# A change to a kernel

A Trainium2 kernel in raw Bass. Each change is traced through the code before it is run; then its result is given, and at the end why.

## The inputs

From the reference program:

~~~python
kernel_name = 'mk_decoder_postln_d2_seqx_r4_f9eee0'
~~~

The reference program's inputs, by name, type and shape:

~~~text
x: float32 [8, 256, 256]
ctx_1024: float32 [8, 256, 256]
_lenS2: int32 [8]
mask_Bx1x1xS2_if1: int32 [8, 1, 1, 256]
L0_attn_proj_q: float32 [8, 256, 128]
L0_attn_proj_k: float32 [256, 128]
L0_attn_proj_v: float32 [256, 128]
L0_attn_proj_o: float32 [8, 256, 128]
L0_xattn_W: float32 [256, 256]
L0_xattn_b: float32 [256]
L0_ffn_ln1_w: float32 [256]
L0_ffn_ln2_w: float32 [256]
L0_ffn_wq: float32 [256, 256]
L0_ffn_wk: float32 [256, 256]
L0_ffn_wv: float32 [256, 256]
L0_ffn_wo: float32 [256, 256]
L0_ffn_gate_w: float32 [8, 256]
L0_ffn_w1: float32 [8, 512, 256]
L0_ffn_w2: float32 [8, 256, 512]
L0_ffn_w3: float32 [8, 512, 256]
L1_attn_a: float32 [256]
L1_attn_b: float32 [256]
L1_attn_w_out: float32 [256, 256]
L1_attn_b_out: float32 [256]
L1_xattn_Wv: float32 [256, 256]
L1_xattn_bv: float32 [256]
L1_xattn_Wk: float32 [256, 256]
L1_xattn_bk: float32 [256]
L1_xattn_Wq: float32 [256, 256]
L1_xattn_bq: float32 [256]
L1_xattn_Wo: float32 [256, 256]
L1_xattn_bo: float32 [256]
L1_ffn_Wr: float32 [256, 8]
L1_ffn_br: float32 [8]
L1_ffn_W1: float32 [8, 256, 1024]
L1_ffn_b1: float32 [8, 1024]
L1_ffn_W2: float32 [8, 1024, 256]
L1_ffn_b2: float32 [8, 256]
~~~

## The kernel

This version passes the check below. Parts that the changes do not touch are left out, as marked.

~~~python
from contextlib import ExitStack
import concourse.bass as bass
from concourse import mybir
F32 = mybir.dt.float32
I32 = mybir.dt.int32
U32 = mybir.dt.uint32
ALU = mybir.AluOpType
ACT = mybir.ActivationFunctionType
AX = mybir.AxisListType
P = 128
B = 8
S = 256
D = 256
T2 = S // P
D2 = D // P
H0 = 8
HM = 16
HD = D // HM
E = 8
F0 = 512
FT0 = F0 // P
F1 = 1024
FT1 = F1 // P
TOK = B * S
REG = TOK + P
SLOTS = 2 * TOK // P + E
EPS = 1e-5
NEG0 = -1e13
NEG1 = -1e20
U_A = H0 + 1 + HM
U_C = HM
SQ0 = float(D) ** 0.5
SQM = float(HD) ** 0.5
BIG = 3e38
def build(nc, A, out):
    with ExitStack() as ctx:
        def sb(name, shape, dt=F32):
            return ctx.enter_context(nc.sbuf_tensor("s_" + name, shape, dt))
        def sem(name):
            return ctx.enter_context(nc.semaphore(name))
        rows_d = nc.dram_tensor("rows_by_expert", [E * REG, D], F32, kind="Internal").ap()
        y_d = nc.dram_tensor("expert_out", [SLOTS * P, D], F32, kind="Internal").ap()
        hx_d = nc.dram_tensor("residual", [B, P, T2 * D], F32, kind="Internal").ap()
        bank = [ctx.enter_context(nc.psum_tensor(f"bank{i}", [P, 2, 256], F32)) for i in range(8)]
        sc_ps = bank[0:2]
        pt_ps = bank[2:4]
        W_BANK = (bank[4], bank[7])
        F_BANK = (bank[5], bank[6])
# ... lines 49 to 74 left out
        half = sb("half", [P, T2])
# ... lines 76 to 91 left out
        def act_tile(name):
            return sb(name, [P, 2, 256])
# ... lines 94 to 96 left out
        QT = sb("QT", [P, H0, S])
        OT = sb("OT", [P, H0, S])
        KT = sb("KT", [P, S])
        V = sb("V", [P, T2, P])
        probs = [act_tile(f"probs{i}") for i in range(3)]
        probsT = [act_tile(f"probsT{i}") for i in range(2)]
        cW = act_tile("cW")
        r = act_tile("r")
        x1 = act_tile("x1")
        xb = act_tile("xb")
# ... lines 107 to 120 left out
        rr0 = sb("rr0", [P, 3, T2])
# ... lines 122 to 136 left out
        def expert_of(c):
            return last_expert if isinstance(c, int) and c == B - 1 else (W1s, W2s, b1s[:], b2s[:])
# ... lines 139 to 141 left out
            def __init__(self, name):
                self.st = sb(name + "_st", [P, T2, 6])
                self.mv = sb(name + "_mv", [P, T2, 2])
                self.ve = sb(name + "_ve", [P, T2])
                self.rstd = sb(name + "_rstd", [P, T2])
                self.stats, self.mean, self.var, self.root = (
                    sem(name + s) for s in ("_stats", "_mean", "_var", "_root"))
        nA, nC, nF = Norm("na"), Norm("nc"), Norm("nf")
# ... lines 150 to 169 left out
        tiles = sb("tiles", [P, E])
# ... lines 171 to 182 left out
        slot_r = sb("slot_r", [P, SLOTS], I32)
        zero = cW[:, 0, :]
        gidx = sb("gidx", [P, 4], U32)
        yk = [cW, mask0]
        yf = sb("yf", [P, B * T2 * 2])
        ymul = sb("ymul", [P, B * T2, 2, E])
# ... lines 189 to 201 left out
        rF, xF = wqm, wkm
        const_in = sem("const_in")
        w0_in = sem("w0_in")
        wA_in = sem("wA_in")
        wM_in = sem("wM_in")
        wC_in = sem("wC_in")
        consts = sem("consts")
        cv = sem("cv")
        xT_in = sem("xT_in")
        x_in = sem("x_in")
        cT_in = sem("cT_in")
        w_filled = [sem("w_filled0"), sem("w_filled1")]
        w_copied = [sem("w_copied0"), sem("w_copied1")]
        f_filled = [sem("f_filled0"), sem("f_filled1")]
        f_copied = [sem("f_copied0"), sem("f_copied1")]
        scores = sem("scores")
        smax = sem("smax")
        expd = sem("expd")
        sums_inv = sem("sums_inv")
        normed = sem("normed")
        turned = sem("turned")
        turned_sb = sem("turned_sb")
        x1_ok = sem("x1_ok")
        x2_ok = sem("x2_ok")
        route_pos = sem("route_pos")
        n1_ok = sem("n1_ok")
        xb_ok = sem("xb_ok")
        len_ok = sem("len_ok")
        mask_ok = sem("mask_ok")
        inv_m = sem("inv_m")
        hx_ok = sem("hx_ok")
# ... lines 233 to 273 left out
        def need(eng, s, n):
            if isinstance(n, int) and n <= 0:
                return
            eng.wait_ge(s, n)
        def apart(eng):
            eng.nop(nofuse=True)
        class Work:
            def __init__(self, banks, filled, copied, per, base):
                self.banks, self.filled, self.copied, self.per, self.base = banks, filled, copied, per, base
            def ps(self, i):
                return self.banks[i % 2]
            def n(self, b, i):
                return b * self.per[i % 2] + (self.base[i % 2] + i // 2)
            def free(self, eng, b, i):
                need(eng, self.copied[i % 2], self.n(b, i))
            def full(self, eng, b, i):
                need(eng, self.filled[i % 2], self.n(b, i) + 1)
            def out(self, eng, b, i):
                need(eng, self.copied[i % 2], self.n(b, i) + 1)
            def fill(self, ins, i):
                ins.then_inc(self.filled[i % 2], 1)
            def copy(self, ins, i):
                ins.then_inc(self.copied[i % 2], 1)
        (ATTN0, X1T, XATT, N1T, QM, KM, VM) = range(8, 15)
        HEADS0 = 15
        WA = Work(W_BANK, w_filled, w_copied, (12, 11), (0, 0))
        CTXW = 5
        (OMT, PROJ, N2T, LOGIT, RANK) = range(6, 11)
        F_FIRST = Work(F_BANK, f_filled, f_copied, (6, 5), (0, 0))
        F_NEXT = Work(F_BANK, f_filled, f_copied, (6, 5), (-3, -2))
        F_LAST = Work(F_BANK, f_filled, f_copied, (6, 5), (-6, -5))
        def FA(b):
            return F_NEXT if not isinstance(b, int) or 0 < b < B else F_FIRST if b == 0 else F_LAST
        (O1T, PROJ1, X3T, SSM, X5T, ROUTE, X4T, DOWN, K1, Q1, V1) = (1, 3, 5, 7, 8, 9, 10, 11, 12, 13, 14)
        UP = (0, 2, 4, 6)
        UP_AT = (0, 1, 3, 4)
        HEADS1 = 0
        WC = Work(W_BANK, w_filled, w_copied, (4, 4), (12 * B, 11 * B))
        BEGIN = (X3T, SSM, X4T, K1, Q1, V1)
        FIRST = (K1, V1, X3T, SSM, X4T, Q1)
        END = (O1T, PROJ1, X5T, ROUTE)
        EXPERT = (*UP, DOWN)
        class Bodies(Work):
            def n(self, b, i):
                if not isinstance(b, int):
                    return b * self.per[i % 2] + (self.n(2, i) - 2 * self.per[i % 2])
                done = [(-1, j) for j in FIRST]
                done += [(c, j) for c in range(B + 2) for j in range(15)
                        if (j in BEGIN and c + 1 < B) or (j in END and 0 <= c - 1 < B) or (j in EXPERT and c >= 2)]
                return self.base[i % 2] + sum(1 for u in done[:done.index((b, i))] if u[1] % 2 == i % 2)
        FC = Bodies(F_BANK, f_filled, f_copied, (8, 7), (6 * B, 5 * B))
        U0 = U_A * B
        block = ctx.enter_context(nc.Block())
        @block.sync
        def _(sp):
# ... lines 329 to 343 left out
            def residual_out(b):
                sp.wait_ge(hx_ok, b + 1)
                sp.dma_start(hx_d[bass.ds(b, 1)].rearrange("e p n -> p (e n)"),
                             xb[:].rearrange("p a b -> p (a b)")).then_inc(hx_out, 16)
            def loads(b, first, last):
                if not last:
# ... lines 350 to 373 left out
            def cT_load(b):
                sp.dma_start(cT[:], A["cT"][bass.ds(b, 1)].rearrange("e p a n -> p (e a) n")).then_inc(cT_in, 16)
# ... lines 376 to 379 left out
            def slot_load(t, p, first):
                s = 2 * t + p
                if not first:
                    sp.wait_ge(b_x, s - 1)
                apart(sp)
                row = sp.value_load(slot_r[0:1, bass.ds(s, 1)], min_val=0, max_val=E * REG - P)
                sp.dma_start(xg[p], rows_d[bass.ds(row, P)]).then_inc(xg_in[p], 16)
            def slot_store(t, p):
                s = 2 * t + p
                sp.wait_ge(b_ys, s + 1)
                sp.dma_start(y_d[bass.ds(s * P, P)], yo[p]).then_inc(y_out[p], 16)
# ... lines 391 to 406 left out
            def x_load(b):
                sp.dma_start(x[:], hx_d[bass.ds(b, 1)].rearrange("e p n -> p (e n)")).then_inc(hx_in, 16)
            def mask_load(b):
                sp.dma_start(mask_i[:], A["mask"][bass.ds(b, 1)].rearrange("b n -> (b n)").partition_broadcast(P)).then_inc(mi_in, 16)
# ... lines 411 to 424 left out
            def store_c(b):
                sp.wait_ge(f_out, b + 1)
                sp.dma_start(out[bass.ds(b, 1)].rearrange("e (a p) n -> p (e a) n", p=P), xF[:]).then_inc(out_done, 16)
            def body(b, load, expert, store):
                if load:
                    sp.wait_ge(comb, b + 2)
# ... lines 431 to 452 left out
        def _(g):
            g.memset(ident[:], 0.0).then_inc(cv, 1)
            g.memset(upper[:], 1.0).then_inc(cv, 1)
            g.memset(ones[:], 1.0).then_inc(consts, 1)
            g.memset(half[:], -0.5).then_inc(consts, 1)
            g.memset(run[:], 0.0).then_inc(consts, 1)
            g.wait_ge(cv, 2)
# ... lines 460 to 474 left out
            def root(n, k):
                g.wait_ge(n.var, k)
                g.tensor_tensor(n.rstd[:], n.ve[:], half[:], ALU.pow).then_inc(n.root, 1)
            pc = sb("pc", [P, 1])
            qn = sb("qn", [P, T2])
            def end(b):
                FA(b).out(g, b, PROJ)
                g.wait_ge(x2_ok, b)
                g.tensor_tensor(xb[:], h[:], x2[:], ALU.add).then_inc(hx_ok, 1)
                root(nA, 4 * b)
                g.wait_ge(pos_ok, b)
                apart(g)
                for t in range(T2):
                    for k in range(2):
                        j = 2 * t + k
                        g.indirect_dma_start(rows_d, bass.IndirectOffsetOnAxis(ap=posu[:, j:j + 1], axis=0),
                                             n2[:, t, :], None).then_inc(scattered, 16)
            def layer0(b, first):
                g.tensor_copy(pc[:], lens[:, bass.ds(b, 1)]).then_inc(len_ok, 1)
                g.wait_ge(len_ok, 2 * b + 2)
                apart(g)
                g.tensor_scalar(qn[:], qi[:], pc[:, 0:1], NEG0 * SQ0, ALU.is_ge, ALU.mult).then_inc(len_ok, 1)
                g.wait_ge(len_ok, 2 * b + 3)
                apart(g)
# ... lines 499 to 521 left out
            def gather(b):
                need(g, comb, b)
                need(g, yk_in, 64 * b)
                g.tensor_copy(gidx[:], yu_all[:, bass.ds(b, 1), :].rearrange("p b n -> p (b n)")).then_inc(gi, 1)
                g.wait_ge(gi, b + 1)
                apart(g)
                for t in range(T2):
                    for k in range(2):
                        j = 2 * t + k
                        g.indirect_dma_start(yk[k][:, t, :], None, y_d,
                                             bass.IndirectOffsetOnAxis(ap=gidx[:, j:j + 1], axis=0)).then_inc(yk_in, 16)
            def body(b, begin, end, more, expert):
                if expert:
                    ffn_part(b - 2)
# ... lines 536 to 554 left out
            def ffn_part(b):
                g.wait_ge(ex_in, 64 * (b + 1))
                g.wait_ge(x5_ok, b + 1)
                need(g, f_out, b)
                for t in range(T2):
                    ins = g.tensor_tensor(rF[:, t, :], x5[:, t, :], expert_of(b)[3], ALU.add)
                ins.then_inc(f_r, 1)
# ... lines 562 to 577 left out
        def _(a):
            def exps(src, dst, bias, scale, acc, nm):
                a.wait_ge(smax, nm)
                for t in range(T2):
                    ins = a.activation(dst[:, t, :], src[:, t, :], ACT.Exp, bias=bias[:, t:t + 1], scale=scale,
                                       accum_out=acc(t))
                ins.then_inc(expd, 1)
            def copy_f(b, i):
                FA(b).full(a, b, i)
                ps = FA(b).ps(i)
                if i > 0:
                    ins = a.activation(QT[:, 2 * i - 2:2 * i, :], ps[:], ACT.Copy)
                else:
                    a.activation(KT[:], ps[:, 0, :], ACT.Copy)
                    ins = a.activation(V[:], ps[:, 1, :].rearrange("p (t n) -> p t n", t=2), ACT.Copy)
                FA(b).copy(ins, i)
            def four_heads(W, b, i0, i, OTq):
                if i >= 6 and i % 4 == 2:
                    g = (i - 6) // 4
                    if g >= 2:
                        W.full(a, b, i0 + 2 * g - 3)
                    copy_half(W, b, i0 + 2 * g, OTq[:, g % 2, :])
            def copy_half(W, b, i, dst):
                W.full(a, b, i)
                W.copy(a.activation(dst, W.ps(i)[:, 0, :], ACT.Copy), i)
            def copy_w(W, b, i, dst):
                W.full(a, b, i)
                W.copy(a.activation(dst, W.ps(i)[:], ACT.Copy), i)
# ... lines 606 to 608 left out
            def end(b, i):
                if i == 0:
                    copy_w(FA(b), b, OMT, tT[:])
                if i == 6:
                    copy_w(FA(b), b, N2T, nT[:])
            def end_exp(b):
                a.wait_ge(dl_ok, b)
                a.activation(el[:], dl[:], ACT.Exp).then_inc(el_ok, 1)
            def layer0(b, first, last):
                for i in range(H0 + 3):
# ... lines 619 to 624 left out
                    if 2 <= i < H0 + 2:
                        k = i - 2
                        a.wait_ge(turned, U_A * b + (k + 1))
                        a.activation(probsT[k % 2][:], pt_ps[k % 2][:], ACT.Copy).then_inc(turned_sb, 1)
                    if i >= 3:
                        j = i - 3
# ... lines 631 to 674 left out
            def slot_x(s, p, first):
                a.wait_ge(b_x, s + 1)
                if not first:
                    a.wait_ge(b_h, s - 1)
                a.activation(xgT[p], bank[p][:, 0, :].rearrange("p (t n) -> p t n", t=2), ACT.Copy).then_inc(b_xs, 1)
            def slot_gate(s, p, first):
                a.wait_ge(b_h, s + 1)
                if not first:
                    a.wait_ge(b_hid, s - 1)
                a.activation(gate[p], bank[2 + 2 * p][:].rearrange("p a b -> p (a b)"), ACT.Silu).then_inc(b_gate, 1)
            def slot_out(s, p, first):
                a.wait_ge(b_t, s + 1)
                if not first:
                    need(a, b_y, s - 1)
                a.activation(hidT[p], bank[6][:].rearrange("p a (c n) -> p (a c) n", n=P), ACT.Copy).then_inc(b_ts, 1)
            def slots(t, first=False, last=False):
                for p in range(2):
                    s = 2 * t + p
                    slot_gate(s, p, first)
                    if not (last and p == 1):
                        slot_x(s + 1, 1 - p, first and p == 0)
                    slot_out(s, p, first)
# ... lines 697 to 702 left out
            def ffn_up(b, i):
                FC.full(a, b, UP[i])
                if i == 0:
                    a.wait_ge(ex_in, 64 * (b - 1))
                for j in range(2):
                    f = 2 * i + j
                    ins = a.activation(hF[:, f, :], FC.ps(UP[i])[:, j, :], ACT.Relu, bias=expert_of(b - 2)[2][:, f:f + 1])
                FC.copy(ins, UP[i])
            def keys(b):
                FC.full(a, b, K1)
                for t in range(D2):
                    a.activation(kFe[:, t, :], FC.ps(K1)[:, t, :], ACT.Identity, bias=bke[:, t:t + 1],
                                 scale=even[:, 0:1])
                    ins = a.activation(kFo[:, t, :], FC.ps(K1)[:, t, :], ACT.Identity, bias=bko[:, t:t + 1],
                                       scale=odd[:, 0:1])
                FC.copy(ins, K1)
            def between(b, i, begin, end, expert):
                if expert and i in UP_AT:
                    ffn_up(b, UP_AT.index(i))
                if end:
                    if i == 0:
                        copy_w(FC, b, O1T, oT)
                    if i == 6:
                        FC.full(a, b, X5T)
                        for t in range(D2):
                            ins = a.activation(x5T[:, t, :], FC.ps(X5T)[:, t, :], ACT.Copy, accum_out=msum[:, t:t + 1])
                        FC.copy(ins, X5T)
                if begin:
                    if i == 3:
                        FC.full(a, b, X3T)
                        for t in range(D2):
                            ins = a.activation(x3T[:, t, :], FC.ps(X3T)[:, t, :], ACT.Copy, scale=bvec[:, t:t + 1])
                        FC.copy(ins, X3T)
                    if i == 9:
                        copy_w(FC, b, X4T, x4T[:])
                    if i == 16:
                        keys(b)
                    if i == 17:
                        FC.full(a, b, Q1)
                        for t in range(D2):
                            ins = a.activation(qF[:, t, :], FC.ps(Q1)[:, t, :], ACT.Identity, bias=bq1[:, t:t + 1])
                        FC.copy(ins, Q1)
            def body(b, begin, heads, end, expert):
                for i in range(HM + 3):
                    if heads and i < HM:
                        u = U_C * b + (U0 + i)
                        exps(probs[i % 3], probs[i % 3], nmax[:, i % 4], -1.0, lambda t: rsm[:, t, i:i + 1], u + 1)
                    if heads:
                        four_heads(WC, b, HEADS1, i, OTq1)
                    between(b, i, begin, end, expert)
            a.wait_ge(consts, 16)
            keys(-1)
# ... lines 755 to 764 left out
        def _(pe):
            def mm(o, l, rh, k, n):
                return pe.matmul(o, l, rh, start=(k == 0), stop=(k == n - 1))
            def proj(b, i):
                FA(b).free(pe, b, i)
                ps = FA(b).ps(i)
                if i > 0:
                    for j in range(2):
                        hh = 2 * i - 2 + j
                        for t in range(D2):
                            ins = mm(ps[:, j, :], wq0[:, t, hh * P:(hh + 1) * P], xT[:, t, :], t, D2)
                else:
                    for t in range(D2):
                        mm(ps[:, 0, :], wk0[:, t, :], xT[:, t, :], t, D2)
                    for m in range(T2):
                        for t in range(D2):
                            ins = mm(ps[:, 1, m * P:(m + 1) * P], xT[:, t, m * P:(m + 1) * P], wv0[:, t, :], t, D2)
                FA(b).fill(ins, i)
            def turn(W, b, i, src):
                W.free(pe, b, i)
                for t in range(T2):
                    for d in range(D2):
                        ins = pe.transpose(W.ps(i)[:, d, t * P:(t + 1) * P], src[:, t, d * P:(d + 1) * P], ident[:])
                W.fill(ins, i)
            def lin(W, b, i, lT, rh, n=D):
                W.free(pe, b, i)
                for t in range(T2):
                    for d in range(D2):
                        ins = mm(W.ps(i)[:, t, 0:n], lT[:, d, t * P:(t + 1) * P], rh[:, d, :], d, D2)
                W.fill(ins, i)
            def linT(W, b, i, w, xt):
                W.free(pe, b, i)
                for o in range(D2):
                    for d in range(D2):
                        ins = mm(W.ps(i)[:, o, :], w[:, d, o * P:(o + 1) * P], xt[:, d, :], d, D2)
                W.fill(ins, i)
            def turn_probs(src, k, u, ringed):
                if ringed:
                    pe.wait_ge(turned_sb, u - 1)
                for t in range(T2):
                    for m in range(T2):
                        ins = pe.transpose(pt_ps[k % 2][:, m, t * P:(t + 1) * P], src[:, t, m * P:(m + 1) * P], ident[:])
                ins.then_inc(turned, 1)
            def heads(W, b, u_of, q, ke, ko, ring, OTq, i0, between, values=None):
                for i in range(HM + 5):
# ... lines 810 to 849 left out
            def end(b, i):
                W = FA(b)
# ... lines 852 to 863 left out
            def end_ranks(b):
                W = FA(b)
                pe.wait_ge(cnt_ok, b)
                W.free(pe, b, RANK)
                rk = W.ps(RANK)[:, 0, :]
                mm(rk[:, 0:E], upper[:], cnt[:, 0, :], 0, 1)
                mm(rk[:, E:2 * E], upper[:], cnt[:, 1, :], 0, 2)
                mm(rk[:, E:2 * E], ones[:], cnt[:, 0, :], 1, 2)
                mm(rk[:, 2 * E:3 * E], ones[:], cnt[:, 0, :], 0, 2)
                W.fill(mm(rk[:, 2 * E:3 * E], ones[:], cnt[:, 1, :], 1, 2), RANK)
            def layer0(b, first, last):
                def u(k):
                    return U_A * b + k
                FA(b).out(pe, b, 0)
                for i in range(H0 + 3):
# ... lines 879 to 889 left out
                        turn_probs(probs[k % 3], k, u(k), k >= 2)
                    if i >= 3:
                        k = i - 3
                        pe.wait_ge(turned_sb, u(k) + 1)
                        WA.free(pe, b, k)
                        for m in range(T2):
                            ins = mm(WA.ps(k)[:, 0, :], V[:, m, :], probsT[k % 2][:, m, :], m, T2)
                        WA.fill(ins, k)
                    if not first:
                        end(b, i)
                WA.out(pe, b, H0 - 2)
                WA.out(pe, b, H0 - 1)
                for t in range(T2):
                    for k in range(H0):
                        ins = mm(WA.ps(ATTN0)[:, t, :], OT[:, k, t * P:(t + 1) * P], wo0[:, k, :], k, H0)
                    if t == 0 and not first:
                        end_ranks(b)
                WA.fill(ins, ATTN0)
                if not last:
                    pe.wait_ge(xT_in, 16 * (b + 2))
                    proj(b + 1, 0)
                    proj(b + 1, 1)
                pe.wait_ge(x1_ok, b + 1)
                turn(WA, b, X1T, x1)
                WA.out(pe, b, X1T)
                for t in range(T2):
                    for d in range(D2):
                        ins = mm(sc_ps[0][:, t, :], tT[:, d, t * P:(t + 1) * P], cT[:, d, :], d, D2)
                ins.then_inc(scores, 1)
                if not last:
                    proj(b + 1, 2)
                pe.wait_ge(expd, u(H0) + 1)
                turn_probs(probs[2], 0, 0, False)
                pe.wait_ge(turned_sb, u(H0) + 1)
                lin(WA, b, XATT, probsT[0], cW)
                if not last:
                    proj(b + 1, 3)
                pe.wait_ge(n1_ok, b + 1)
                turn(WA, b, N1T, r)
                WA.out(pe, b, N1T)
                linT(WA, b, QM, wqm, nT)
                linT(WA, b, KM, wkm, nT)
                lin(WA, b, VM, nT, wvm)
                WA.out(pe, b, QM)
                WA.out(pe, b, KM)
                def between(i):
                    if not last and i == 0:
                        proj(b + 1, 4)
                    if not last and i == 1:
                        pe.wait_ge(cT_in, 16 * (b + 2))
                        lin(FA(b + 1), b + 1, CTXW, cT, wx)
                heads(WA, b, lambda k: U_A * b + (H0 + 1 + k), QTm, KTe, KTo, ring0, OTq0, HEADS0, between,
                      lambda: WA.out(pe, b, VM))
            layer0(0, True, False)
            with pe.Fori(1, B - 1) as b:
# ... lines 945 to 949 left out
            def slot_x(t, p):
                pe.wait_ge(xg_in[p], 16 * (t + 1))
                for d in range(D2):
                    ins = pe.transpose(bank[p][:, 0, d * P:(d + 1) * P], xg[p][:, d * P:(d + 1) * P], ident[:])
                ins.then_inc(b_x, 1)
            def slot_up(s, p, first):
                e = pe.value_load(slot_e[0:1, bass.ds(s, 1)], min_val=0, max_val=E - 1)
                pe.wait_ge(b_xs, s + 1)
                if not first:
                    pe.wait_ge(b_hid, s - 1)
                for w, o in ((w1, 2), (w3, 3)):
                    for d in range(D2):
                        ins = mm(bank[o + 2 * p][:].rearrange("p a b -> p (a b)"), xgT[p][:, d, :],
                                 w[:, bass.ds(e, 1), d, :].rearrange("p e n -> p (e n)"), d, D2)
                ins.then_inc(b_h, 1)
                return e
            def slot_t(s, p, first):
                pe.wait_ge(b_hid, s + 1)
                if not first:
                    pe.wait_ge(b_ts, s)
                for f in range(FT0):
                    ins = pe.transpose(bank[6][:].rearrange("p a b -> p (a b)")[:, f * P:(f + 1) * P],
                                       hid[p][:, f * P:(f + 1) * P], ident[:])
                ins.then_inc(b_t, 1)
            def slot_down(s, p, first):
                e = pe.value_load(slot_e[0:1, bass.ds(s, 1)], min_val=0, max_val=E - 1)
                pe.wait_ge(b_ts, s + 1)
                if not first:
                    pe.wait_ge(b_ys, s)
                for f in range(FT0):
                    ins = mm(bank[7][:, 0, :], hidT[p][:, f, :], w2[:, bass.ds(e, 1), f, :].rearrange("p e n -> p (e n)"),
                             f, FT0)
                ins.then_inc(b_y, 1)
            pe.wait_ge(plan, 14)
            pe.wait_ge(wM_in, 48 * B)
            def slots(t, first=False, last=False):
                for p in range(2):
                    s = 2 * t + p
                    slot_up(s, p, first)
                    if not (last and p == 1):
                        slot_x(t + p, 1 - p)
                    if not (first and p == 0):
                        slot_down(s - 1, 1 - p, first)
                    slot_t(s, p, first and p == 0)
# ... lines 994 to 1000 left out
            def ffn_up(b, i):
                FC.free(pe, b, UP[i])
                for j in range(2):
                    f = 2 * i + j
                    for d in range(D2):
                        ins = mm(FC.ps(UP[i])[:, j, :], expert_of(b - 2)[0][:, d, f * P:(f + 1) * P], x5T[:, d, :], d, D2)
                FC.fill(ins, UP[i])
            def ffn_down(b, t):
                if t == 0:
                    FC.out(pe, b, UP[3])
                    FC.free(pe, b, DOWN)
                for f in range(FT1):
                    ins = mm(FC.ps(DOWN)[:, t, :], hF[:, f, t * P:(t + 1) * P], expert_of(b - 2)[1][:, f, :], f, FT1)
                if t == T2 - 1:
                    FC.fill(ins, DOWN)
            def keys(b):
                pe.wait_ge(cT_in, 16 * B + 16 * (b + 2))
                linT(FC, b, K1, wk1, cT)
            def body(b, begin, with_heads, end, expert, steps=range(HM + 5)):
                def between(i):
                    if expert and i in UP_AT:
                        if i == 0:
                            pe.wait_ge(ex_in, 64 * (b - 1))
                        ffn_up(b, UP_AT.index(i))
                    if expert and i in (11, 13):
                        ffn_down(b, (i - 11) // 2)
                    if end:
                        if i == 0:
                            WC.out(pe, b - 1, HEADS1 + 7)
                            turn(FC, b, O1T, On)
                        if i == 2:
                            FC.out(pe, b, O1T)
                            lin(FC, b, PROJ1, oT, wo1)
                        if i == 6:
                            pe.wait_ge(x5_ok, b)
                            turn(FC, b, X5T, x5)
                        if i == 8:
                            FC.out(pe, b, X5T)
                            FC.free(pe, b, ROUTE)
                            for d in range(D2):
                                ins = mm(FC.ps(ROUTE)[0:1, 0, 0:E], msum[:, d:d + 1], wr[:, d, :], d, D2)
                            FC.fill(ins, ROUTE)
                    if begin:
                        if i == 3:
                            pe.wait_ge(x3_ok, b + 2)
                            turn(FC, b, X3T, x3)
                        if i == 5:
                            pe.wait_ge(scan_ok, b + 2)
                            lin(FC, b, SSM, yT, wout)
                        if i == 9:
                            pe.wait_ge(x4_ok, b + 2)
                            turn(FC, b, X4T, x4)
                        if i == 16:
                            keys(b)
                        if i == 17:
                            FC.out(pe, b, X4T)
                            linT(FC, b, Q1, wq1, x4T)
                    if begin and i == 20:
                        lin(FC, b, V1, cT, wv1)
                if with_heads:
                    FC.out(pe, b - 1, K1)
                    FC.out(pe, b - 1, Q1)
                    heads(WC, b, lambda k: U_C * b + (U0 + k), qF, kFe, kFo, ring1, OTq1, HEADS1, between,
                          lambda: FC.out(pe, b - 1, V1))
                else:
                    for i in steps:
                        between(i)
            pe.wait_ge(wC_in, 16 * 7)
            keys(-1)
            lin(FC, -1, V1, cT, wv1)
            body(-1, True, False, False, False, (3, 5, 9, 17))
            body(0, True, True, False, False)
# ... lines 1073 to 1079 left out
        def _(v):
# ... lines 1081 to 1083 left out
            v.tensor_reduce(even[:], idv[:, :, 0, :], AX.XY, ALU.add).then_inc(consts, 1)
            v.tensor_reduce(odd[:], idv[:, :, 1, :], AX.XY, ALU.add).then_inc(consts, 1)
            v.wait_ge(consts, 14)
            v.wait_ge(const_in, 16 * 11)
            v.tensor_scalar(bke[:], bk1[:], even[:, 0:1], None, ALU.mult)
            v.tensor_scalar(bko[:], bk1[:], odd[:, 0:1], None, ALU.mult).then_inc(consts, 1)
            def finish_norm(n, k, src, dst, done, mean=True):
                v.wait_ge(n.root, k + 1)
                for t in range(T2):
                    if mean:
                        ins = v.tensor_scalar(dst[:, t, :], src[:, t, :], n.mv[:, t, 0:1], n.rstd[:, t:t + 1],
                                              ALU.subtract, ALU.mult)
                    else:
                        ins = v.tensor_scalar(dst[:, t, :], src[:, t, :], n.rstd[:, t:t + 1], None, ALU.mult)
                ins.then_inc(done, 1)
            def stats(n, k, ks, src):
                for t in range(T2):
                    ins = v.bn_stats(n.st[:, t, :], src[:, t, :])
                ins.then_inc(n.stats, 1)
                v.wait_ge(n.stats, k + 1)
                apart(v)
                for t in range(T2):
                    ins = v.bn_aggr(n.mv[:, t, :], n.st[:, t, :])
                ins.then_inc(n.mean, 1)
                v.wait_ge(n.mean, ks + 1)
                v.tensor_scalar(n.ve[:], n.mv[:, :, 1], EPS, None, ALU.add).then_inc(n.var, 1)
            def squares(n, k, src, junk):
                for t in range(T2):
                    ins = v.tensor_tensor_reduce(junk[:, t, :], src[:, t, :], src[:, t, :], 1.0, 0.0, ALU.mult, ALU.add,
                                                 n.st[:, t, 0:1])
                ins.then_inc(n.stats, 1)
                v.wait_ge(n.stats, k + 1)
                v.tensor_scalar(n.ve[:], n.st[:, :, 0], 1.0 / D, EPS, ALU.mult, ALU.add).then_inc(n.var, 1)
            def max_of(u, k):
                v.wait_ge(scores, u + 1)
                v.tensor_reduce(nmax[:, k % 4, :], sc_ps[k % 2][:], AX.X, ALU.max, negate=True).then_inc(smax, 1)
            def masked_max(u, k, mask, scale, src, dst):
                v.wait_ge(scores, u + 1)
                apart(v)
                for t in range(T2):
                    ins = v.tensor_tensor_reduce(dst[:, t, :], src[:, t, :], mask(t), -scale, BIG, ALU.add, ALU.min,
                                                 nmax[:, k % 4, t:t + 1])
                ins.then_inc(smax, 1)
            def copy_turned(u, k, used=None, ring=None):
                v.wait_ge(turned, u + 1)
                if used:
                    used()
                dst = probsT[k % 2][:] if ring is None else ring[k % len(ring)]
                v.tensor_copy(dst, pt_ps[k % 2][:]).then_inc(turned_sb, 1)
            def copy_ring(W, b, i0, u, k, ring):
                n = len(ring)
                copy_turned(u, k, (lambda: W.full(v, b, i0 + 2 * ((k - n) // 4))) if k >= n else None, ring)
            def head_out(W, b, i0, g, n, ue):
                v.wait_ge(expd, ue)
                hs = slice(4 * g, 4 * g + 4)
                v.reciprocal(rrm[:, :, hs], rsm[:, :, hs]).then_inc(inv_m, 1)
                v.wait_ge(inv_m, 4 * n + (g + 1))
                i = i0 + 2 * g + 1
                W.full(v, b, i)
                for t in range(T2):
                    ins = v.tensor_tensor(On[:, t, 64 * g:64 * g + 64].rearrange("p (h n) -> p h n", n=HD),
                                          W.ps(i)[:, t, 0:P].rearrange("p (h n) -> p h n", n=32)[:, :, 0:HD],
                                          rrm[:, t, hs].unsqueeze(2).broadcast_to([P, 4, HD]), ALU.mult)
                W.copy(ins, i)
            RT = 8
            def end_sum(b):
                W, c = FA(b), b - 1
                W.full(v, b, PROJ)
                ins = v.tensor_tensor(h[:], W.ps(PROJ)[:], x2[:], ALU.add)
                W.copy(ins, PROJ)
                W.out(v, b, PROJ)
                need(v, scattered, 64 * c)
                squares(nA, 4 * c + 3, h, n2)
            def end_norm(b):
                c = b - 1
                v.wait_ge(nA.root, 4 * c + 4)
                for t in range(T2):
                    ins = v.scalar_tensor_tensor(n2[:, t, :], h[:, t, :], nA.rstd[:, t:t + 1], ln2w[:], ALU.mult, ALU.mult)
                ins.then_inc(n2_ok, 1)
            def end_choice(b):
                W, c = FA(b), b - 1
                W.full(v, b, LOGIT)
                W.copy(v.tensor_copy(lg[:], W.ps(LOGIT)[:, :, 0:E]), LOGIT)
                W.out(v, b, LOGIT)
                apart(v)
                for t in range(T2):
                    ins = v.max(mx[:, t, :], lg[:, t, :])
                ins.then_inc(rt, 1)
                v.wait_ge(rt, RT * c + 1)
                apart(v)
                for t in range(T2):
                    ins = v.max_index(mi[:, t, :], mx[:, t, :], lg[:, t, :])
                ins.then_inc(rt, 1)
                v.tensor_tensor(dl[:], mx[:, :, 1], mx[:, :, 0], ALU.subtract).then_inc(dl_ok, 1)
                v.wait_ge(rt, RT * c + 2)
                v.tensor_copy(mf[:], mi[:, :, 0:2]).then_inc(rt, 1)
                v.wait_ge(rt, RT * c + 3)
                for t in range(T2):
                    for k in range(2):
                        ins = v.tensor_scalar(sel[:, t, k, :], ei[:], mf[:, t, k:k + 1], None, ALU.is_equal)
                ins.then_inc(rt, 1)
                v.wait_ge(rt, RT * c + 4)
                v.tensor_tensor(cnt[:], sel[:, :, 0, :], sel[:, :, 1, :], ALU.add).then_inc(cnt_ok, 1)
                v.tensor_copy(sel_all[:, bass.ds(c, 1), :].rearrange("p b n -> p (b n)"),
                              sel[:].rearrange("p t k e -> p (t k e)"))
            def end_rows(b):
                W, c = FA(b), b - 1
                v.wait_ge(el_ok, c + 1)
                v.tensor_scalar(e1[:], el[:], 1.0, None, ALU.add).then_inc(rt, 1)
                v.wait_ge(rt, RT * c + 5)
                v.reciprocal(pk[:, :, 0], e1[:]).then_inc(rt, 1)
                v.wait_ge(rt, RT * c + 6)
                v.tensor_tensor(pk[:, :, 1], pk[:, :, 0], el[:], ALU.mult).then_inc(rt, 1)
                W.full(v, b, RANK)
                v.tensor_tensor(rank[:], W.ps(RANK)[:, 0, 0:2 * E].rearrange("p (t e) -> p t e", t=2),
                                run[:].unsqueeze(1).broadcast_to([P, T2, E]), ALU.add).then_inc(route_pos, 1)
                v.wait_ge(route_pos, 3 * c + 1)
                W.copy(v.tensor_tensor(run[:], W.ps(RANK)[:, 0, 2 * E:3 * E], run[:], ALU.add), RANK)
                W.out(v, b, RANK)
                v.wait_ge(rt, RT * c + 7)
                v.tensor_copy(pk_all[:, bass.ds(c, 1), :].rearrange("p b n -> p (b n)"), pk[:].rearrange("p t k -> p (t k)"))
                v.tensor_copy(rank_all[:, bass.ds(c, 1), :].rearrange("p b n -> p (b n)"), rank[:].rearrange("p t e -> p (t e)"))
                v.tensor_tensor(rowat[:], rank[:], ebase[:].unsqueeze(1).broadcast_to([P, T2, E]), ALU.add).then_inc(rt, 1)
                v.wait_ge(rt, RT * c + 8)
                for k in range(2):
                    ins = v.tensor_tensor(rowsel[:, :, k, :], sel[:, :, k, :], rowat[:], ALU.mult)
                ins.then_inc(route_pos, 1)
                v.wait_ge(route_pos, 3 * c + 2)
                v.tensor_reduce(posf[:], rowsel[:].rearrange("p t k e -> p (t k) e"), AX.X, ALU.add).then_inc(route_pos, 1)
                v.wait_ge(route_pos, 3 * c + 3)
                v.tensor_copy(posu[:], posf[:]).then_inc(pos_ok, 1)
            def layer0(b, first):
                def u(k):
                    return U_A * b + k
                for i in range(H0 + 1):
                    if i < H0:
                        max_of(u(i), i)
                    if 1 <= i <= H0:
                        k = i - 1
                        v.wait_ge(expd, u(k) + 1)
                        v.reciprocal(rr0[:, k % 3, :], rs0[:, k % 3, :]).then_inc(sums_inv, 1)
                        v.wait_ge(sums_inv, (H0 + 1) * b + k + 1)
                        for t in range(T2):
                            ins = v.tensor_scalar(probs[k % 3][:, t, :], probs[k % 3][:, t, :],
                                                  rr0[:, k % 3, t:t + 1], None, ALU.mult)
                        ins.then_inc(normed, 1)
                    if not first and i == 3:
                        end_sum(b)
                    if not first and i == 4:
                        end_norm(b)
                if not first:
                    end_choice(b)
                    end_rows(b)
                v.wait_ge(x_in, 16 * (b + 1))
                WA.full(v, b, ATTN0)
                ins = v.tensor_tensor(r[:], WA.ps(ATTN0)[:], x[:], ALU.add)
                WA.copy(ins, ATTN0)
                WA.out(v, b, ATTN0)
                stats(nA, 4 * b, 2 * b, r)
                finish_norm(nA, 4 * b, r, x1, x1_ok)
                v.wait_ge(mask_ok, b + 1)
                masked_max(u(H0), 0, lambda t: mask0[:, t, :], 1.0 / SQ0, sc_ps[0], probs[2])
                copy_turned(u(H0), 0)
                v.wait_ge(expd, u(H0) + 1)
                v.reciprocal(rr0[:, 0, :], rs0[:, 0, :]).then_inc(sums_inv, 1)
                v.wait_ge(sums_inv, (H0 + 1) * b + H0 + 1)
                v.wait_ge(xb_ok, b + 1)
                WA.full(v, b, XATT)
                for t in range(T2):
                    ins = v.scalar_tensor_tensor(r[:, t, :], WA.ps(XATT)[:, t, :], rr0[:, 0, t:t + 1], xb[:, t, :],
                                                 ALU.mult, ALU.add)
                WA.copy(ins, XATT)
                WA.out(v, b, XATT)
                stats(nA, 4 * b + 1, 2 * b + 1, r)
                finish_norm(nA, 4 * b + 1, r, x2, x2_ok)
                v.wait_ge(x2_ok, b + 1)
                squares(nA, 4 * b + 2, x2, r)
                finish_norm(nA, 4 * b + 2, x2, r, n1_ok, mean=False)
                WA.full(v, b, VM)
                WA.copy(v.tensor_copy(Vm, WA.ps(VM)[:]), VM)
                for i in range(HM + 2):
                    if i < HM:
                        max_of(u(H0 + 1 + i), i)
                    if i >= 2:
                        k = i - 2
                        copy_ring(WA, b, HEADS0, u(H0 + 1 + k), k, ring0)
                    if i >= 9 and i % 4 == 1:
                        g = (i - 9) // 4
                        head_out(WA, b, HEADS0, g, b, u(H0 + 1 + 4 * g + 3) + 1)
# ... lines 1273 to 1282 left out
            def link(ins):
                step[0] += 1
                ins.then_inc(plan, 1)
                v.wait_ge(plan, step[0])
            link(v.tensor_tensor(tcmp[:], run[:].unsqueeze(2).broadcast_to([P, E, TOK // P]),
                                 thr[:].unsqueeze(1).broadcast_to([P, E, TOK // P]), ALU.is_gt))
            link(v.tensor_reduce(tiles[:], tcmp[:], AX.X, ALU.add))
            link(v.tensor_tensor_scan(tend[:], ones[:, 0:E], tiles[:], 0.0, ALU.mult, ALU.add))
            link(v.tensor_tensor(tbeg[:], tend[:], tiles[:], ALU.subtract))
            link(v.tensor_tensor(padf[:], run[:], ebase[:], ALU.add))
            link(v.tensor_scalar(padf[:], padf[:], pidx[:, 0:1], None, ALU.add))
# ... lines 1294 to 1307 left out
            assert step[0] == 14
            v.tensor_scalar(ybase[:], tbeg[:], float(P), None, ALU.mult).then_inc(route_pos, 1)
            v.wait_ge(route_pos, 3 * B + 2)
            ra = rank_all[:].rearrange("p b (t e) -> p (b t) e", e=E)
# ... lines 1312 to 1319 left out
            def slot(s, p, first):
                v.wait_ge(b_gate, s + 1)
                if not first:
                    v.wait_ge(b_t, s - 1)
                v.tensor_tensor(hid[p], bank[3 + 2 * p][:].rearrange("p a b -> p (a b)"), gate[p], ALU.mult).then_inc(b_hid, 1)
            def slot_y(t, p, first):
                s = 2 * t + p
                v.wait_ge(b_y, s + 1)
                if not first:
                    need(v, y_out[p], 16 * t)
                v.tensor_copy(yo[p], bank[7][:, 0, :]).then_inc(b_ys, 1)
# ... lines 1331 to 1333 left out
            def slots(t):
                slot(2 * t, 0, False)
                slot_y(t - 1, 1, False)
                slot(2 * t + 1, 1, False)
                slot_y(t, 0, False)
# ... lines 1339 to 1342 left out
            def combine(b):
                v.wait_ge(yk_in, 64 * (b + 1))
                v.wait_ge(hx_in, 16 * (b + 1))
                v.tensor_copy(pk[:].rearrange("p t k -> p (t k)"), pk_all[:, bass.ds(b, 1), :].rearrange("p b n -> p (b n)")).then_inc(comb1, 1)
                v.wait_ge(comb1, 2 * b + 1)
                for t in range(T2):
                    ins = v.scalar_tensor_tensor(r[:, t, :], yk[0][:, t, :], pk[:, t, 0:1], x[:, t, :], ALU.mult, ALU.add)
                ins.then_inc(comb1, 1)
                v.wait_ge(comb1, 2 * b + 2)
                for t in range(T2):
                    ins = v.scalar_tensor_tensor(r[:, t, :], yk[1][:, t, :], pk[:, t, 1:2], r[:, t, :], ALU.mult, ALU.add)
                ins.then_inc(comb, 1)
                v.wait_ge(comb, b + 1)
                stats(nC, 2 * b, 2 * b, r)
            def finish_expert(b):
                need(v, out_done, 16 * b)
                finish_norm(nF, b, rF, xF, f_out)
            def mask_of(b):
                v.wait_ge(smax, U_C * b + U0)
                v.wait_ge(mi_in, 16 * (b + 1))
                v.tensor_scalar(mask1[:], mask_i[:], 0.0, NEG1, ALU.is_equal, ALU.mult).then_inc(mask1_ok, 1)
            def between(b, i, begin, end, expert):
                if i == 0 and begin:
                    combine(b + 1)
                if expert and i == 14:
                    FC.full(v, b, DOWN)
                    v.wait_ge(f_r, b - 1)
                    FC.copy(v.tensor_tensor(rF[:], FC.ps(DOWN)[:], rF[:], ALU.add), DOWN)
                    FC.out(v, b, DOWN)
                    stats(nF, b - 2, b - 2, rF)
                if expert and i == 15:
                    finish_expert(b - 2)
                if i == 1 and begin:
                    finish_norm(nC, 2 * (b + 1), r, x3, x3_ok)
                if i == 3 and end:
                    v.wait_ge(x4b_ok, b)
                    FC.full(v, b, PROJ1)
                    FC.copy(v.tensor_tensor(r5, FC.ps(PROJ1)[:], x4b, ALU.add), PROJ1)
                    FC.out(v, b, PROJ1)
                    stats(nA, b + (4 * B - 1), b + (2 * B - 1), r5)
                if i == 4 and end:
                    need(v, f_r, b - 1)
                    finish_norm(nA, b + (4 * B - 1), r5, x5, x5_ok)
                if i == 4 and begin:
                    FC.out(v, b, X3T)
                    for t in range(D2):
                        ins = v.tensor_tensor_scan(yT[:, t, :], ah[:, t:t + 1].broadcast_to([P, S]), x3T[:, t, :], 0.0,
                                                   ALU.mult, ALU.add)
                    ins.then_inc(scan_ok, 1)
                if i == 6 and begin:
                    FC.full(v, b, SSM)
                    v.wait_ge(x3b_ok, b + 2)
                    FC.copy(v.tensor_tensor(r[:], FC.ps(SSM)[:], xb[:], ALU.add), SSM)
                    FC.out(v, b, SSM)
                    stats(nC, 2 * (b + 1) + 1, 2 * (b + 1) + 1, r)
                if i == 7 and begin:
                    need(v, x4b_ok, b + 1)
                    finish_norm(nC, 2 * (b + 1) + 1, r, x4, x4_ok)
                if i == 9 and end:
                    FC.full(v, b, ROUTE)
                    FC.copy(v.scalar_tensor_tensor(lr[:], FC.ps(ROUTE)[0:1, 0, 0:E], 1.0 / S, br1[:], ALU.mult, ALU.add), ROUTE)
                    FC.out(v, b, ROUTE)
                    apart(v)
                    v.max(lmx[:], lr[:]).then_inc(rt1, 1)
                    v.wait_ge(rt1, b)
                    apart(v)
                    v.max_index(lmi[:], lmx[:], lr[:]).then_inc(pick_ok, 1)
                if i == 16 and begin:
                    mask_of(b + 1)
            def values(b):
                FC.full(v, b, V1)
                FC.copy(v.tensor_tensor(vF, FC.ps(V1)[:], bv1[:].unsqueeze(1).broadcast_to([P, 2, D]), ALU.add), V1)
            def body(b, begin, heads, end, expert):
                if heads:
                    v.wait_ge(mask1_ok, b + 1)
# ... lines 1418 to 1447 left out
    def tiled(w):
        return np.asarray(w).reshape(2, P, -1).transpose(1, 0, 2)
    def a(name):
        return np.asarray(inputs[name])
    def turned(x):
        return x.reshape(B, S, 2, P).transpose(0, 3, 2, 1)
# ... lines 1454 to 1496 left out
def kernel(**inputs):
    import concourse.bacc as _bacc
    from concourse.bass_utils import run_bass_kernel_spmd as _run
    nc = _bacc.Bacc("TRN2", target_bir_lowering=False, num_devices=1)
    arrays, A = {}, {}
    for name, v in lay(inputs).items():
        arrays[f"in_{name}"] = v
        A[name] = nc.dram_tensor(f"in_{name}", v.shape, mybir.dt.from_np(v.dtype), kind="ExternalInput").ap()
    out = nc.dram_tensor("out_0", [B, S, D], F32, kind="ExternalOutput").ap()
    build(nc, A, out)
    r = _run(nc, [arrays], core_ids=[0])
    return r.results[0]["out_0"]
~~~

## The check

Each version is built for the chip and then run in the instruction-level simulator with its race detector on. The run must end, and the outputs must be finite and agree with the reference within bounds. A version can fail by a data race, a semaphore race, a deadlock, NaN or inf, wrong values, a read of memory that it has not written, or a refusal by the build. The simulator fills memory that was never written with NaN and refuses most reads of bytes that still belong to an earlier tile.

## Change 1, to the kernel above

~~~diff
--- before.py
+++ after.py
@@ -214,6 +214,8 @@
         w_copied = [sem("w_copied0"), sem("w_copied1")]
         f_filled = [sem("f_filled0"), sem("f_filled1")]
         f_copied = [sem("f_copied0"), sem("f_copied1")]
+        first_half = sem("first_half")
+        half_sum = sem("half_sum")
         scores = sem("scores")
         smax = sem("smax")
         expd = sem("expd")
@@ -786,11 +788,13 @@
                     for d in range(D2):
                         ins = pe.transpose(W.ps(i)[:, d, t * P:(t + 1) * P], src[:, t, d * P:(d + 1) * P], ident[:])
                 W.fill(ins, i)
-            def lin(W, b, i, lT, rh, n=D):
+            def lin(W, b, i, lT, rh, n=D, half=False):
                 W.free(pe, b, i)
                 for t in range(T2):
                     for d in range(D2):
                         ins = mm(W.ps(i)[:, t, 0:n], lT[:, d, t * P:(t + 1) * P], rh[:, d, :], d, D2)
+                    if half and t == 0:
+                        ins.then_inc(first_half, 1)
                 W.fill(ins, i)
             def linT(W, b, i, w, xt):
                 W.free(pe, b, i)
@@ -902,6 +906,8 @@
                 for t in range(T2):
                     for k in range(H0):
                         ins = mm(WA.ps(ATTN0)[:, t, :], OT[:, k, t * P:(t + 1) * P], wo0[:, k, :], k, H0)
+                    if t == 0:
+                        ins.then_inc(first_half, 1)
                     if t == 0 and not first:
                         end_ranks(b)
                 WA.fill(ins, ATTN0)
@@ -921,7 +927,7 @@
                 pe.wait_ge(expd, u(H0) + 1)
                 turn_probs(probs[2], 0, 0, False)
                 pe.wait_ge(turned_sb, u(H0) + 1)
-                lin(WA, b, XATT, probsT[0], cW)
+                lin(WA, b, XATT, probsT[0], cW, half=True)
                 if not last:
                     proj(b + 1, 3)
                 pe.wait_ge(n1_ok, b + 1)
@@ -1096,8 +1102,16 @@
                     else:
                         ins = v.tensor_scalar(dst[:, t, :], src[:, t, :], n.rstd[:, t:t + 1], None, ALU.mult)
                 ins.then_inc(done, 1)
-            def stats(n, k, ks, src):
-                for t in range(T2):
+            def sum_halves(b, j, i, add, n):
+                v.wait_ge(first_half, 2 * b + (j + 1))
+                add(0).then_inc(half_sum, 1)
+                v.wait_ge(half_sum, 2 * b + (j + 1))
+                v.bn_stats(n.st[:, 0, :], r[:, 0, :])
+                WA.full(v, b, i)
+                WA.copy(add(1), i)
+                WA.out(v, b, i)
+            def stats(n, k, ks, src, tiles=range(T2)):
+                for t in tiles:
                     ins = v.bn_stats(n.st[:, t, :], src[:, t, :])
                 ins.then_inc(n.stats, 1)
                 v.wait_ge(n.stats, k + 1)
@@ -1235,11 +1249,9 @@
                     end_choice(b)
                     end_rows(b)
                 v.wait_ge(x_in, 16 * (b + 1))
-                WA.full(v, b, ATTN0)
-                ins = v.tensor_tensor(r[:], WA.ps(ATTN0)[:], x[:], ALU.add)
-                WA.copy(ins, ATTN0)
-                WA.out(v, b, ATTN0)
-                stats(nA, 4 * b, 2 * b, r)
+                sum_halves(b, 0, ATTN0,
+                           lambda t: v.tensor_tensor(r[:, t, :], WA.ps(ATTN0)[:, t, :], x[:, t, :], ALU.add), nA)
+                stats(nA, 4 * b, 2 * b, r, (1,))
                 finish_norm(nA, 4 * b, r, x1, x1_ok)
                 v.wait_ge(mask_ok, b + 1)
                 masked_max(u(H0), 0, lambda t: mask0[:, t, :], 1.0 / SQ0, sc_ps[0], probs[2])
@@ -1248,13 +1260,10 @@
                 v.reciprocal(rr0[:, 0, :], rs0[:, 0, :]).then_inc(sums_inv, 1)
                 v.wait_ge(sums_inv, (H0 + 1) * b + H0 + 1)
                 v.wait_ge(xb_ok, b + 1)
-                WA.full(v, b, XATT)
-                for t in range(T2):
-                    ins = v.scalar_tensor_tensor(r[:, t, :], WA.ps(XATT)[:, t, :], rr0[:, 0, t:t + 1], xb[:, t, :],
-                                                 ALU.mult, ALU.add)
-                WA.copy(ins, XATT)
-                WA.out(v, b, XATT)
-                stats(nA, 4 * b + 1, 2 * b + 1, r)
+                sum_halves(b, 1, XATT,
+                           lambda t: v.scalar_tensor_tensor(r[:, t, :], WA.ps(XATT)[:, t, :], rr0[:, 0, t:t + 1],
+                                                            xb[:, t, :], ALU.mult, ALU.add), nA)
+                stats(nA, 4 * b + 1, 2 * b + 1, r, (1,))
                 finish_norm(nA, 4 * b + 1, r, x2, x2_ok)
                 v.wait_ge(x2_ok, b + 1)
                 squares(nA, 4 * b + 2, x2, r)
~~~

### Trace

1. Hunks in order.
- New semaphores `first_half` and `half_sum`.
- `lin` gains `half=False`; when set, the last matmul of `t == 0` increments `first_half`.
- PE `layer0`, ATTN0 loop: the last `k` matmul of `t == 0` increments `first_half`.
- PE: `lin(WA, b, XATT, probsT[0], cW, half=True)`.
- DVE: new `sum_halves` (waits on `first_half`, `half_sum`, `w_filled`, `w_copied`; touches `r`, `n.st`, a PSUM bank); `stats` gains `tiles`.
- DVE ATTN0: one whole add becomes two half adds over `WA.ps(ATTN0)`, `x`, `r`, then `stats(..., (1,))`.
- DVE XATT: the two half operations over `WA.ps(XATT)`, `rr0`, `xb`, `r`, already in a loop over `t`, now go through `sum_halves`, then `stats(..., (1,))`.

2. The name `half`. The parameter of `lin` shadows the SBUF tile `half` only inside `lin`, which never uses the tile. GpSimd's `root` still reads the tile from the outer scope. All other `lin` calls keep the default. The other callers of `stats` (nC, nF, nA in the second phase) get `range(T2)` and emit what they emitted before.

3. Banks and bytes. `range(8, 15)` gives ATTN0 = 8 and XATT = 10. Both are even, so `WA.ps` is `W_BANK[0]` = `bank[4]` for both. Its shape is `[P, 2, 256]` fp32: 2 × 256 × 4 = 2048 bytes per partition, one whole bank. Half `t = 0` is bytes 0–1023 and half `t = 1` is bytes 1024–2047, each on all 128 partitions. The two halves therefore share the bank and all four quadrants.

4. Counts of `first_half`. PE increments it twice per `layer0(b)`: after ATTN0 `t = 0` and after XATT `t = 0`. Matmuls complete in program order, so the values arrive as 1, 2 for b = 0; 7, 8 for b = 3; 15, 16 for b = 7. DVE waits `2 * b + (j + 1)`: 1, 2; 7, 8; 15, 16. The values match. Can the XATT increment arrive before the ATTN0 wait is passed? PE reaches XATT only after `pe.wait_ge(x1_ok, b + 1)`, which DVE raises after the first `sum_halves`. The next ATTN0 increment follows `pe.wait_ge(n1_ok, b + 1)`, raised after the second. Each wait is met by exactly one increment.

5. Counts of `half_sum`. DVE increments it on `add(0)` and waits for the same running count, 1 to 16. That wait orders the write of `r[:, 0, :]` before `v.bn_stats(n.st[:, 0, :], r[:, 0, :])` on the same engine. The counts `w_filled[0]` and `w_copied[0]` are unchanged: `W.fill(ins, i)` still sits on the last matmul of `t = 1`, and `WA.copy(add(1), i)` gives one increment per use. The matmul that carries `first_half` is the last of `t = 0`, so no instruction carries two increments.

6. ATTN0 for b = 0. PE issues eight matmuls into `bank[4][:, 0, :]`, the eighth with `first_half` → 1. With `first` true, `end_ranks` is skipped, so the next PE instructions are eight matmuls into `bank[4][:, 1, :]` with no wait in front. DVE has passed `x_in ≥ 16`, then `first_half ≥ 1`, and issues `add(0)`, which reads `bank[4][:, 0, :]`. Does anything order that read against the eight writes of `t = 1`? The line `WA.full(v, b, i)` stood before the read in the old code; in `sum_halves` it comes after `add(0)` and the `bn_stats`. PE does not wait on `half_sum` anywhere. The read and the writes are unordered. The Trainium skill, PSUM — Partial Sum Buffer, states that a TensorE write and a VectorE read on one bank × quadrant at once collide even at disjoint columns, and that guarding must go by bank × quadrant, not address. The disjoint byte ranges of step 3 do not close this: it is a PSUM bank conflict in the first trip.

7. ATTN0 for b = 3 and b = 7. Here `end_ranks(b)` lies between the halves, with waits on `cnt_ok` and `W.free(pe, b, RANK)`; it writes an `F_BANK` bank. DVE raises `cnt_ok` in `end_choice(b)`, then in `end_rows(b)` waits `W.full(v, b, RANK)`. So `add(0)` comes after the RANK matmuls, which is just when PE starts `t = 1` on `bank[4]`. Those waits delay both sides and order neither against the other; the conflict repeats.

8. XATT. `lin` issues two matmuls into `[:, 0, 0:256]`, increments `first_half` (2 for b = 0), and issues two into `[:, 1, 0:256]` at once. DVE's `add(0)` waits `xb_ok`, `sums_inv` and `first_half`, none of which follows the `t = 1` matmuls. The same bank, `bank[4]`, is read while possibly being written, once more per trip.

9. Values apart from the collision. The first matmul of `t = 1` has `start=True`, which clears written-bits over the bank and leaves the data. The `t = 0` group is complete by then, so half 0 holds its final sum and the arithmetic is what it was.

10. Reuse of the bank. The next PE writer after ATTN0 is XATT, behind `W.free` on `w_copied[0]`, incremented by `add(1)`. `add(0)` is complete before `add(1)` issues, through the `half_sum` wait, so the release covers both reads.

11. `n.st` and `r`. `bn_stats` of half 0 carries no increment; the one of half 1 increments `n.stats`, and `v.wait_ge(n.stats, k + 1)` precedes both `bn_aggr`. The VectorE queue is strict FIFO and half 0's instruction sits ahead of `add(1)`, whose completion `WA.out` waits for. The count stays one per call. The earlier access to `nA.st` before ATTN0 is `squares` in `end_sum`, whose reader increments `n.var`, followed by the `nA.root` wait in `end_norm`. Before XATT, the `bn_aggr` reads are behind `n.mean`. For `r`, the last DVE read in `finish_norm` raises `x1_ok`, which PE waits on before it can reach the XATT increment. PE's read in `turn(WA, b, N1T, r)` precedes the next ATTN0 matmuls in completion order, so `first_half` covers it. These hazards close.

12. Operands. Each half add has one PSUM tensor input and fp32 SBUF operands starting at partition 0, with the shape `[P, 256]`; these are legal on VectorE. `x`, `xb` and `rr0[:, 0]` are read behind the same waits as before, which all precede `sum_halves`. No memory is added, and two semaphores are small growth.

13. Left out are parts of `layer0`, `end`, `heads` and `loads`; the verdict does not rest on them.

14. Weighing. Semaphore counts match on every trip, no cycle is added because PE gains no wait and raises `first_half` before the `w_filled` increment that DVE already waited for, and `half_sum` is raised just before its wait, and no unwritten memory is read. The fault that remains is DVE's `add(0)` reading `bank[4]` with nothing ordering it against PE's `t = 1` matmuls into the same bank and quadrants. The missing order exists on every schedule and is first met at ATTN0 of b = 0, then at XATT. A detector that tracked PSUM only by bytes would let it through, but bank conflicts count among the failures. The forecast is a data race in the form of a PSUM bank conflict.

Verdict before the run: it fails with a data race (chance of passing: 7 in 100).

### Result

The version failed with a data race.

~~~text
PsumBankConflict: PSUM bank conflict (core 0): DVE READ(bank4) and the earlier PE WRITE(bank4) both use PSUM bank 4, partitions 0-31, and nothing orders them: the earlier instruction is PE instruction #106 and engine DVE is only synchronized with PE instructions through #98.
Prior Instruction I-2234 :  PE Matmult out=[dt.float32@bank4_set+256:[[512, 128], [1, 256]]] in=[dt.float32@s_wo0_set+1792:[[2048, 128], [1, 256]], dt.float32@s_OT_set+1920:[[2048, 128], [1, 128]]] start_tensor_calc=False stop_tensor_calc=True tile_size=(128, 128) tile_position=(0, 0)  update:S[w_filled0]++1
Current Instruction I-5573 : DVE TensorTensor wait:S[first_half]>=1 out=[dt.float32@s_r_set:[[512, 128], [1, 256]]] in=[dt.float32@bank4_set:[[512, 128], [1, 256]], dt.float32@s_x_set:[[512, 128], [1, 256]]] op=AluOpType.add  update:S[half_sum]++1
~~~

## Trying a fix

Steps 6 and 8 found this: DVE I-5573 reads bank 4 after `first_half` (PE #98), unordered with PE #106, I-2234, writing at +256. Putting each `t = 1` half in idle bank 7, for ATTN0 and XATT, separates them and keeps the overlap that a PE wait would shorten.

~~~diff
--- before.py
+++ after.py
@@ -793,5 +793,5 @@
                 for t in range(T2):
                     for d in range(D2):
-                        ins = mm(W.ps(i)[:, t, 0:n], lT[:, d, t * P:(t + 1) * P], rh[:, d, :], d, D2)
+                        ins = mm(W.ps(i + t if half else i)[:, t, 0:n], lT[:, d, t * P:(t + 1) * P], rh[:, d, :], d, D2)
                     if half and t == 0:
                         ins.then_inc(first_half, 1)
@@ -906,5 +906,5 @@
                 for t in range(T2):
                     for k in range(H0):
-                        ins = mm(WA.ps(ATTN0)[:, t, :], OT[:, k, t * P:(t + 1) * P], wo0[:, k, :], k, H0)
+                        ins = mm(WA.ps(ATTN0 + t)[:, t, :], OT[:, k, t * P:(t + 1) * P], wo0[:, k, :], k, H0)
                     if t == 0:
                         ins.then_inc(first_half, 1)
@@ -1251,5 +1251,5 @@
                 v.wait_ge(x_in, 16 * (b + 1))
                 sum_halves(b, 0, ATTN0,
-                           lambda t: v.tensor_tensor(r[:, t, :], WA.ps(ATTN0)[:, t, :], x[:, t, :], ALU.add), nA)
+                           lambda t: v.tensor_tensor(r[:, t, :], WA.ps(ATTN0 + t)[:, t, :], x[:, t, :], ALU.add), nA)
                 stats(nA, 4 * b, 2 * b, r, (1,))
                 finish_norm(nA, 4 * b, r, x1, x1_ok)
@@ -1262,5 +1262,5 @@
                 v.wait_ge(xb_ok, b + 1)
                 sum_halves(b, 1, XATT,
-                           lambda t: v.scalar_tensor_tensor(r[:, t, :], WA.ps(XATT)[:, t, :], rr0[:, 0, t:t + 1],
+                           lambda t: v.scalar_tensor_tensor(r[:, t, :], WA.ps(XATT + t)[:, t, :], rr0[:, 0, t:t + 1],
                                                             xb[:, t, :], ALU.mult, ALU.add), nA)
                 stats(nA, 4 * b + 1, 2 * b + 1, r, (1,))
~~~

`add(0)` reads bank 4 while PE writes bank 7. PE passes `WA.out` for head 7 or X1T before borrowing bank 7, and `x1_ok` or `n1_ok` follows `add(1)` before its next writer. The counts stay on `w_filled[0]` and `w_copied[0]`, so none shifts. The remaining risk is a hidden fault on `r`, `n.st` or a left-out access; the printed waits weigh against it. Chance of passing: 90 in 100.

The patched version passed the check.

The run confirms the patched version end to end on the simulator, though it was not run on a chip. The patch cures the fault and keeps the early half sum; it gives up no overlap. Its cost is a looser record: `w_filled[1]` and `w_copied[1]` do not count the borrowed use of bank 7, so `x1_ok` and `n1_ok` must stay ahead of that bank's next writers. The ATTN0 and XATT edits were not tested apart.

## Why change 1 failed

The rule comes from the Trainium skill, PSUM — Partial Sum Buffer: a TensorE write and a VectorE read must not touch one bank and quadrant unordered, even at different columns. Before the change, `WA.full(v, b, ATTN0)` and `WA.full(v, b, XATT)` stood before the first read and held it until the bank's last matmul.

A chip is exposed as well: that page reports a `PSUM_COLLISION` error and mostly wrong read data when such accesses overlap in time.

The trace in hindsight. Step 6 decided it, on the bank geometry of step 3. The result settles the doubt of step 14: between two engines, here a PE write and a DVE read, the detector judges PSUM by bank and quadrant, not by bytes alone. The failing run stopped at the first pair, so the conflicts of steps 7 and 8 (later trips, `XATT`) were not shown by it. The patched version ran all trips with the semaphores and waits of the change unaltered, which bears out the counts of steps 4 and 5. Step 11 rested partly on left-out lines: the PE loop over `layer0` is only partly printed, and the `root` calls for the first norms are not printed.

To carry over. When a change signals early so that VectorE or ScalarE can start on part of a matmul result, check whether the part being read and the part still being written share a PSUM bank and quadrant; a `[P, 2, 256]` fp32 tile is one bank, so either the read is ordered against every matmul into it, or the later part goes to another bank that is free.
